# A change to a kernel

A Trainium2 kernel in raw Bass. Each change is traced through the code before it is run; then its result is given, and at the end why.

## The inputs

From the reference program:

~~~python
kernel_name = 'mk_flamingo_gated_d1_seqx_r4_81cfc3'
~~~

The reference program's inputs, by name, type and shape:

~~~text
x: float32 [16, 256, 512]
ctx_2048: float32 [16, 256, 512]
g_xattn: float32 [1]
g_ffn: float32 [1]
L0_xattn_Wi: float32 [1536, 16]
L0_xattn_bi: float32 [16]
L0_xattn_Wf: float32 [1536, 16]
L0_xattn_bf: float32 [16]
L0_xattn_ln_scale: float32 [512]
L0_ffn_input_ids: int32 [4, 256]
L0_ffn_gate_w: float32 [16, 512]
L0_ffn_gate_b: float32 [16]
L0_ffn_W1: float32 [16, 352, 512]
L0_ffn_W3: float32 [16, 352, 512]
L0_ffn_W2: float32 [16, 512, 352]
L0_ffn_Ws1: float32 [352, 512]
L0_ffn_Ws3: float32 [352, 512]
L0_ffn_Ws2: float32 [512, 352]
~~~

## The kernel

This version passes the check below. Parts that the changes do not touch are left out, as marked.

~~~python
from contextlib import ExitStack
import numpy as np
import concourse.bass as bass
from concourse import mybir
F32 = mybir.dt.float32
F32R = mybir.dt.float32r
BF16 = mybir.dt.bfloat16
U32 = mybir.dt.uint32
ACT = mybir.ActivationFunctionType
ALU = mybir.AluOpType
AX = mybir.AxisListType
P = 128
B, S, D = 16, 256, 512
NH, DH = 16, 32
# ... lines 15 to 19 left out
HB = B // 2
# ... lines 21 to 50 left out
def setup_stage(nc, g, d):
    with ExitStack() as ctx:
        a = Pools(nc, ctx)
        wkv = a.sb("wkv", [P, 2, DC, 2 * NH])
        loaded, const, ch = map(a.sem, ("s0_loaded", "s0_const", "s0_chain"))
# ... lines 56 to 93 left out
        def _(dve):
            dve.wait_ge(loaded, 16 * 3)
            nc.vector.tensor_tensor(g.wc[:, :, :], wkv[:, 0, :, :], wkv[:, 1, :, :], ALU.add).then_inc(ch, 1)
def norm_project_stage(nc, g, d, first):
    tag = "g" if first else "r"
    PAIRS = B // 2
    with ExitStack() as ctx:
# ... lines 101 to 110 left out
        chain, var_ready, rs_ready, xn_ready, turned, xt_ready, projected, part_ready, folded, kept = map(
            a.sem, [f"{tag}_{n}" for n in ("chain", "var_ready", "rs_ready", "xn_ready", "turned", "xt_ready",
                                           "projected", "part_ready", "folded", "kept")])
        if first:
# ... lines 115 to 119 left out
            emptied = a.sem("g_emptied")
            later_in = a.sem("g_later_in")
        else:
            emptied = xt_ready
# ... lines 124 to 127 left out
        def run(eng, step, drain, chain=None, per=0):
            for r in range(R0):
                step(0, r, False)
            with eng.Fori(0, LOOPS) as i:
                if chain:
                    chain.enter(i, per)
                for r in range(R0, R0 + 2):
                    step(i, r, False)
                if chain:
                    chain.leave(LOOPS)
# ... lines 138 to 181 left out
        def _(dve):
            ch = Chain(dve, chain)
            def measure(i, r):
# ... lines 185 to 195 left out
                ch.link(nc.vector.tensor_scalar(var[:, s, :], mv[:, s, :, 1], LN_EPS, None, ALU.add))
# ... lines 197 to 226 left out
        def _(pe):
            def turn(i, r):
                p, s = 2 * i + r, r % 2
                pe.wait_ge(xn_ready, p + 1)
                for k in range(2):
                    if r >= 1:
                        pe.wait_ge(emptied, 2 * p + k - 1)
# ... lines 234 to 276 left out
        def _(act):
# ... lines 278 to 280 left out
            def copy(i, r):
                p = 2 * i + r
                for k in range(2):
# ... lines 284 to 288 left out
                    if first:
                        nc.scalar.activation(g.qT_all[:, bass.ds(n * DC, DC), :], psT[k][:, :, :],
                                             ACT.Copy).then_inc(emptied, 1)
# ... lines 292 to 322 left out
def log1p_exp(nc, c, e, log_u, poly, mask):
    nc.vector.tensor_scalar(mask, e, SMALL_E, None, ALU.is_lt)
    c.link(nc.vector.tensor_scalar(poly, e, -0.25, 1.0 / 3.0, ALU.mult, ALU.add))
    c.link(nc.vector.tensor_tensor(poly, poly, e, ALU.mult))
    c.link(nc.vector.scalar_tensor_tensor(out=poly, in0=poly, scalar=0.5, in1=e, op0=ALU.subtract, op1=ALU.mult))
    c.link(nc.vector.scalar_tensor_tensor(out=poly, in0=poly, scalar=1.0, in1=e, op0=ALU.add, op1=ALU.mult))
    c.link(nc.vector.copy_predicated(log_u, mask.bitcast(U32), poly))
def gate_stage(nc, g, d):
    with ExitStack() as ctx:
# ... lines 332 to 343 left out
        chain, abs_ready, e_ready, exps_go, exps, ex_turned, saved = map(
            a.sem, ["gt_" + n for n in ("chain", "abs", "e", "exps_go", "exps", "ex_turned", "saved")])
        parts_ready, tanh_ready, part_made, rest_ready = map(a.sem, ("gt_parts", "gt_tanh", "gt_part_made", "gt_rest"))
# ... lines 347 to 349 left out
        def _(dve):
            c = Chain(dve, chain)
# ... lines 352 to 354 left out
            for k in range(2):
                dve.wait_ge(head_in[k], 16)
                last = nc.vector.tensor_scalar(f[:, k, :], head[:, k, 1, :], g.bias[:, 1:2], None, ALU.add)
# ... lines 358 to 364 left out
            for k in range(2):
                c.link(nc.vector.tensor_tensor_scan(F[:, k, :], ones[:, :], f[:, k, :], 0.0, ALU.mult, ALU.add))
                c.link(nc.vector.scalar_tensor_tensor(out=am[:, k, 0, :], in0=head[:, k, 0, :], scalar=g.bias[:, 0:1],
                                                      in1=F[:, k, :], op0=ALU.add, op1=ALU.subtract))
                c.link(nc.vector.tensor_tensor_scan(M[:, k, :], am[:, k, 0, :], am[:, k, 0, :], -3.0e38, ALU.max, ALU.max))
                nc.vector.tensor_scalar(am[:, k, 1, :], M[:, k, :], -1.0, None, ALU.mult)
                c.link(nc.vector.tensor_tensor(m[:, k, :], F[:, k, :], M[:, k, :], ALU.add))
                nc.vector.sem_inc(exps_go, 1)
                for q in range(3 if k == 1 else 0):
                    src = (am if q == 0 else rest)[:, k, :, :]
                    c.link(nc.vector.tensor_copy(parts[:, k, :, q, :], src))
                    if q < 2:
                        c.link(nc.vector.tensor_tensor(rest[:, k, :, :], src, parts[:, k, :, q, :], ALU.subtract))
            nc.vector.sem_inc(parts_ready, 1)
            for k in range(2):
                dve.wait_ge(ex_turned, k + 1)
                nc.vector.tensor_copy(g.tmE[:, :, k * P:(k + 1) * P], psE[k][:, :, :])
        @block.scalar
        def _(act):
            nc.scalar.activation(g.tanh[:, :], g.branch[:, :], ACT.Tanh).then_inc(tanh_ready, 1)
            act.wait_ge(abs_ready, 1)
            nc.scalar.activation(e[:, :, :], poly[:, :, :], ACT.Exp, scale=-1.0).then_inc(e_ready, 1)
            act.wait_ge(e_ready, 1)
            nc.scalar.activation(lu[:, :, :], e[:, :, :], ACT.Ln, bias=1.0).then_inc(e_ready, 1)
            for k in range(2):
                act.wait_ge(exps_go, k + 1)
                nc.scalar.activation(ex[:, k, 0, :], am[:, k, 0, 0:P], ACT.Exp, bias=am[:, k, 1, P - 1:P])
                nc.scalar.activation(ex[:, k, 1, :], am[:, k, 1, P:S], ACT.Exp, bias=M[:, k, P - 1:P])
                nc.scalar.activation(ex[:, k, 2:4, :].rearrange("p a t -> p (a t)"), m[:, k, :], ACT.Exp,
                                     scale=-1.0).then_inc(exps, 1)
                for q in range(3 if k == 0 else 0):
                    if q > 0:
                        act.wait_ge(rest_ready, q)
                    nc.scalar.activation(parts[:, 0, :, q, :], (am if q == 0 else rest)[:, 0, :, :],
                                         ACT.Copy).then_inc(part_made, 1)
        @block.tensor
        def _(pe):
            for k in range(2):
                pe.wait_ge(exps, k + 1)
                for n, q in enumerate((0, 2, 3)):
                    last = nc.tensor.transpose(psE[k][:, n, :], ex[:, k, q, :], g.ident[:, :])
                last.then_inc(ex_turned, 1)
        @block.gpsimd
        def _(pool):
            nc.gpsimd.memset(g.aml[:, :, :], 1.0)
            nc.gpsimd.memset(g.amr[:, :, :], 1.0)
            for q in range(2):
                pool.wait_ge(part_made, q + 1)
                nc.gpsimd.tensor_tensor(rest[:, 0, :, :], (am if q == 0 else rest)[:, 0, :, :], parts[:, 0, :, q, :],
                                        ALU.subtract).then_inc(rest_ready, 1)
        @block.sync
        def _(sp):
            for k in range(2):
                sp.dma_start(head[:, k, :, :], d.gt.rearrange("w b h t -> (b h) w t")[k * P:(k + 1) * P]).then_inc(head_in[k], 16)
            for k in range(2):
                sp.wait_ge(exps, k + 1)
                sp.dma_start(d.em.rearrange("b h t -> (b h) t")[k * P:(k + 1) * P], ex[:, k, 1, :]).then_inc(saved, 16)
                if k == 0:
                    sp.wait_ge(part_made, 3)
                else:
                    sp.wait_ge(parts_ready, 1)
                for w in range(2):
                    sp.dma_start(d.am[w].rearrange("q b h t -> (b h) q t")[k * P:(k + 1) * P], parts[:, k, w, :, :]).then_inc(saved, 16)
            sp.wait_ge(saved, 96)
def attention_stage(nc, g, d):
    with ExitStack() as ctx:
        a = Pools(nc, ctx)
        kT = [a.sb(f"kT{u}", [P, DC, S]) for u in range(2)]
        qst = [a.sb(f"qst{u}", [P, DC, S]) for u in range(2)]
        ctxs = [a.sb(f"ctxs{u}", [P, 2, D]) for u in range(2)]
        emb = a.sb("emb", [P, DC, P])
        qsc = a.sb("qsc", [P, DC, P])
        kkw = a.sb("kkw", [P, NH, DH])
        vals = a.sb("vals", [P, 2, NH, DH])
        aml, amr = g.aml, g.amr
        dec = [a.sb(f"dec{c}", [P, 4, 4, P]) for c in range(2)]
        state = a.sb("state", [P, DC, 4, DH])
        back_w = a.sb("back_w", [P, 4, DH + 1])
        outT = a.sb("outT", [P, DC, P])
        numc = [a.sb(f"numc{c}", [P, NH, DH]) for c in range(2)]
        sq = a.sb("sq", [P, NH, DH])
        sm = a.sb("sm", [P, 2, 5, NH])
        psQ = a.ps("psQ", [P, 4, 512])
# ... lines 448 to 457 stand in the diff
        kT_in = [a.sem(f"at_kT_in{u}") for u in range(2)]
        q_in = [a.sem(f"at_q_in{u}") for u in range(2)]
        am_in = [a.sem(f"at_am_in{c}") for c in range(2)]
        block = ctx.enter_context(nc.Block())
# ... lines 462 to 477 stand in the diff
            with eng.Fori(0, LOOPS) as i:
                if chain_obj:
                    chain_obj.enter(i, per)
                for r in range(R0, R0 + RPL):
                    step(i, r, False)
                if chain_obj:
                    chain_obj.leave(LOOPS)
            step(LOOPS, R0, True)
            drain(LOOPS, R0)
        def batch(i, r):
            return 2 * i + r // 2
        @block.sync
        def _(sp):
            def load_keys(b, u):
                sp.dma_start(kT[u][:, :, :], d.ctxT[bass.ds(b, 1)].rearrange("b (c p) t -> p (b c) t", p=P)).then_inc(kT_in[u], 16)
                sp.dma_start(qst[u][:, :, :], g.qT_all[:, bass.ds(b * DC, DC), :]).then_inc(q_in[u], 16)
            def load_ctx(b, u):
                sp.dma_start(ctxs[u][:, :, :], d.ctx[bass.ds(b, 1)].rearrange("b (c p) d -> p (b c) d", p=P)).then_inc(ctx_in[u], 16)
            def load_em(b):
                for k in range(4):
                    src = d.em[bass.ds(b, 1)].rearrange("b (g k) t -> k b g t", k=4)[k]
                    sp.dma_start(emb[32 * k:32 * k + 32, :, :], src.broadcast_to([32, DC, P])).then_inc(em_in, 16)
            def load_decay(b, c):
                lo = 32 * c
                sp.dma_start(aml[lo + 3:lo + 6, :, :], d.am[0][:, bass.ds(b, 1), :, c * P:(c + 1) * P].rearrange(
                    "q b h t -> q (b h) t")).then_inc(am_in[c], 16)
                sp.dma_start(amr[lo:lo + 3, :, :], d.am[1][:, bass.ds(b, 1), :, c * P:(c + 1) * P].rearrange(
                    "q b h t -> q (b h) t")).then_inc(am_in[c], 16)
            def decays_done(n):
                i, r = (0, n) if n < R0 else divmod(n - R0, RPL)
                return uses(i, r if n < R0 else r + R0, LAST2 + 1) + 1
            load_decay(0, 0)
            load_keys(0, 0)
            load_ctx(0, 0)
            load_decay(0, 1)
            load_em(0)
            load_ctx(1, 1)
            for b in range(1, B):
                if b >= 2:
                    sp.wait_ge(qk_done, 2 * b - 2)
                    sp.wait_ge(qsc_ready, b - 1)
                load_keys(b, b % 2)
                sp.wait_ge(filled, decays_done(2 * b - 2))
                load_decay(b, 0)
                sp.wait_ge(qsc_ready, b)
                load_em(b)
                if b + 1 < B:
                    sp.wait_ge(v_ready, 2 * b)
                    sp.wait_ge(kk_ready, b)
                    load_ctx(b + 1, (b + 1) % 2)
                sp.wait_ge(filled, decays_done(2 * b - 1))
                load_decay(b, 1)
        @block.tensor
        def _(pe):
            def ring_free(use):
                pe.wait_ge(emptied, use - 1)
            def decay(i, r, k, out):
                c = r % 2
                if k == 0:
                    pe.wait_ge(am_in[c], 64 * i + 32 * (r // 2 + 1))
                for gg in range(4):
                    h = 4 * gg + k
                    nc.tensor.matmul(out[:, gg * P:(gg + 1) * P], aml[32 * c:32 * c + 6, h, :], amr[32 * c:32 * c + 6, h, :],
                                     start=(gg == 0), stop=(gg == 3), skip_group_check=True)
                nc.tensor.matmul(out[:, :], g.identb[:, :], g.causal[:, :, :].rearrange("p a t -> p (a t)"), start=False,
                                 stop=True, skip_group_check=True).then_inc(filled, 1)
            def queries(i, r):
                n, u, c = 4 * i + r, (r // 2) % 2, r % 2
                if c == 0:
                    pe.wait_ge(kT_in[u], 16 * i + 16 * (r // 4 + 1))
                    pe.wait_ge(q_in[u], 16 * i + 16 * (r // 4 + 1))
                if r >= 1:
                    pe.wait_ge(c_done, 4 * n)
                for gg in range(4):
                    for k in range(4):
                        last = nc.tensor.matmul(psQ[:, k, gg * P:(gg + 1) * P], kT[u][32 * k:32 * k + 32, gg, c * P:(c + 1) * P],
                                                qst[u][32 * k:32 * k + 32, gg, c * P:(c + 1) * P], start=True, stop=True)
                last.then_inc(qk_done, 1)
            def values(i, r, out):
                b, c = batch(i, r), r % 2
                if c == 1:
                    pe.wait_ge(qsc_ready, b + 1)
                    for gg in range(4):
                        last = nc.tensor.matmul(out[:, gg * P:(gg + 1) * P], state[:, gg, :, :].rearrange("p h d -> p (h d)"),
                                                qsc[:, gg, :], start=(gg == 0), stop=False, skip_group_check=True)
                    last.then_inc(inter_done, 1)
                pe.wait_ge(v_ready, 2 * b + c + 1)
                for gg in range(4):
                    for k in range(4):
                        last = nc.tensor.matmul(out[32 * k:32 * k + 32, gg * P:(gg + 1) * P], vals[:, c, 4 * gg + k, :],
                                                dec[c][:, k, gg, :], start=(c == 0 and gg == 0), stop=True,
                                                skip_group_check=True)
                last.then_inc(filled, 1)
            def gather_state(i, r, out):
                b = batch(i, r)
                pe.wait_ge(kk_ready, b + 1)
                pe.wait_ge(v_ready, 2 * b + 1)
                for gg in range(4):
                    for k in range(4):
                        h = 4 * gg + k
                        last = nc.tensor.matmul(out[32 * k:32 * k + 32, gg * DH:(gg + 1) * DH], kkw[:, h, :],
                                                vals[:, 0, h, :], start=True, stop=True)
                last.then_inc(filled, 1)
            def back(i, r, out_use):
                n = 4 * i + r
                pe.wait_ge(emptied, out_use + 1)
                if r >= 1:
                    pe.wait_ge(o_taken, n)
                for gg in range(4):
                    at = (gg % 2) * 132
                    last = nc.tensor.matmul(psO[:, gg // 2, at:at + 132], outT[:, gg, :],
                                            back_w[:, :, :].rearrange("p k e -> p (k e)"), start=True, stop=True)
                last.then_inc(back_done, 1)
            def step(i, r, is_last):
                use = lambda j: uses(i, r, j)
                queries(i, r)
                for k in range(2):
                    ring_free(use(LAST2 + k))
                    decay(i, r, 2 + k, bank(r, LAST2 + k))
# ... lines 597 to 606 stand in the diff
                if r >= 1:
                    back(i, r - 1, use(OUT))
                if not is_last:
                    ring_free(use(next2(r) + 1))
# ... lines 611 to 619 stand in the diff
            run(pe, None, 0, step, drain)
        @block.scalar
        def _(act):
            def exps(r, k, use, src):
                act.wait_ge(filled, use + 1)
                nc.scalar.activation(dec[r % 2][:, k, :, :].rearrange("p a t -> p (a t)"), src[:, :],
                                     ACT.Exp).then_inc(emptied, 1)
            def keep_output(use, src):
                act.wait_ge(filled, use + 1)
                nc.scalar.activation(outT[:, :, :].rearrange("p c t -> p (c t)"), src[:, :], ACT.Copy).then_inc(emptied, 1)
            def keep_state(use, src):
                act.wait_ge(filled, use + 1)
                for k in range(4):
                    last = nc.scalar.activation(state[32 * k:32 * k + 32, :, k, :],
                                                src[32 * k:32 * k + 32, 0:DC * DH].rearrange("p (g e) -> p g e", e=DH),
                                                ACT.Copy, scale=SCALE)
                last.then_inc(emptied, 1)
            def square(i, r):
                n = 4 * i + r
                act.wait_ge(back_done, n + 1)
                if r >= 1:
                    act.wait_ge(red_done, n)
                o = psO[:, :, 0:264].rearrange("p a (h e) -> p a h e", e=DH + 1)[:, :, :, 0:DH]
                nc.scalar.activation(sq[:, :, :].rearrange("p (a h) d -> p a h d", a=2), o, ACT.Square).then_inc(sq_ready, 1)
            def step(i, r, is_last):
                use = lambda j: uses(i, r, j)
                for k in range(2):
# ... lines 647 to 662 stand in the diff
            act.wait_ge(state_zero, 1)
            run(act, None, 0, step, drain)
        @block.vector
        def _(dve):
            c_ = Chain(dve, chain)
            def tm(kind, i, r):
                return g.tmE[:, kind, bass.ds(batch(i, r) * NH, NH)].rearrange("p (a h) -> p a h", a=2)
            def weigh(i, r, k, use):
                n, c = 4 * i + r, r % 2
                dve.wait_ge(emptied, use + 1)
                if k == 0:
                    dve.wait_ge(qk_done, n + 1)
                dk = dec[c][:, k, :, :].rearrange("p a t -> p (a t)")
                nc.vector.scalar_tensor_tensor(out=dk, in0=psQ[:, k, :], scalar=SCALE, in1=dk,
                                               op0=ALU.mult, op1=ALU.mult).then_inc(c_done, 1)
            def take(i, r):
# ... lines 679 to 684 stand in the diff
                nc.vector.tensor_tensor(numc[c][:, :, :].rearrange("p (a h) d -> p a h d", a=2), o[:, :, :, 0:DH],
                                        g.coef[:, :].rearrange("p (a h d) -> p a h d", a=2, d=DH), ALU.mult)
                c_.link(nc.vector.scalar_tensor_tensor(out=half(0), in0=total, scalar=-1.0, in1=tm(1 + c, i, r),
                                                       op0=ALU.mult, op1=ALU.max))
                c_.link(nc.vector.tensor_tensor(half(1), total, half(0), ALU.max))
                nc.vector.sem_inc(o_taken, 1)
                c_.link(nc.vector.tensor_scalar(v[:, 1, :], v[:, 1, :], CELL_EPS, None, ALU.add))
                nc.vector.scalar_tensor_tensor(out=v[:, 2, :], in0=v[:, 1, :], scalar=CELL_EPS, in1=v[:, 1, :],
                                               op0=ALU.mult, op1=ALU.mult)
                c_.link(nc.vector.tensor_reduce(v[:, 3, :], sq[:, :, :], AX.X, ALU.add))
                nc.vector.sem_inc(red_done, 1)
                nc.vector.scalar_tensor_tensor(out=v[:, 4, :], in0=v[:, 3, :], scalar=1.0 / DH, in1=v[:, 2, :],
                                               op0=ALU.mult, op1=ALU.add).then_inc(ve_ready, 1)
            def residual(i, r):
# ... lines 699 to 705 stand in the diff
                    return uses(i, r, LAST2 + k - 2)
                return uses(i, r - 1, next2(r - 1) + k) if r > 0 else k
# ... lines 708 to 720 stand in the diff
        def _(pool):
            c_ = Chain(pool, pch)
            c_.link(nc.gpsimd.memset(back_w[:, :, :], -1.0 / DH))
            for pattern, base, sign, compare, fill in (
                    ([[-DH, 4], [-1, DH + 1]], 0, 1, ALU.not_equal, 1.0 - 1.0 / DH),
                    ([[-DH, 4], [0, DH + 1]], 0, 1, ALU.is_ge, 0.0),
                    ([[DH, 4], [0, DH + 1]], DH - 2, -1, ALU.is_ge, 0.0)):
                c_.link(nc.gpsimd.affine_select(out=back_w[:, :, :], in_=back_w[:, :, :], compare_op=compare, fill=fill,
                                                base=base, pattern=pattern, channel_multiplier=sign))
            c_.link(nc.gpsimd.memset(back_w[:, :, DH:DH + 1], 0.0))
            nc.gpsimd.affine_select(out=back_w[:, :, DH:DH + 1], in_=back_w[:, :, DH:DH + 1], compare_op=ALU.not_equal,
                                    fill=1.0, base=1 - DH, pattern=[[-DH, 4], [0, 1]],
                                    channel_multiplier=1).then_inc(weights_set, 1)
            c_.link(nc.gpsimd.memset(vals[:, :, :, DH - 1:DH], 1.0))
            def keys(i, r):
# ... lines 736 to 748 stand in the diff
                b, u = batch(i, r), (r // 2) % 2
                pool.wait_ge(q_in[u], 16 * i + 16 * (r // 4 + 1))
                pool.wait_ge(em_in, 128 * i + 64 * (r // 2 + 1))
                if r >= 2:
                    pool.wait_ge(inter_done, b)
                nc.gpsimd.tensor_tensor(qsc[:, :, :], qst[u][:, :, P:S], emb[:, :, :], ALU.mult).then_inc(qsc_ready, 1)
            def normalise(i, r):
                n = 4 * i + r
                v = sm[:, r % 2]
                pool.wait_ge(ve_ready, n + 1)
                c_.link(nc.gpsimd.tensor_tensor(v[:, 4, :], v[:, 4, :], g.neghalf[:, 0:NH], ALU.pow))
                nc.gpsimd.tensor_tensor(numc[r % 2][:, :, :], numc[r % 2][:, :, :],
                                        v[:, 4, :].rearrange("p (h o) -> p h o", o=1).broadcast_to([P, NH, DH]),
                                        ALU.mult).then_inc(t_ready, 1)
# ... lines 763 to 776 stand in the diff
        a = Pools(nc, ctx)
        ab, e, lu, mask, sp, score, sel, tmp, pos = [a.sb("rt_" + n, [P, NT, E]) for n in
                                                     ("ab", "e", "lu", "mask", "sp", "score", "sel", "tmp", "pos")]
        oh = a.sb("rt_oh", [P, 2, NT, E])
        chosen = a.sb("rt_chosen", [P, NT, E], BF16)
        tot, keep, upto = [a.sb("rt_" + n, [P, E, NT]) for n in ("tot", "keep", "upto")]
        top = a.sb("rt_top", [P, NT, 8])
        topi = a.sb("rt_topi", [P, NT, 8], U32)
        idx, gk, pk, ok, slot = [a.sb("rt_" + n, [P, 2, NT]) for n in ("idx", "gk", "pk", "ok", "slot")]
        den = a.sb("rt_den", [P, NT])
        ps_before = a.ps("rt_before", [P, NT, E])
        ps_total = a.ps("rt_total", [P, NT, E])
        chain, abs_ready, e_ready, sp_ready, score_ready, chosen_ready, counted = map(
            a.sem, ["rt_" + n for n in ("chain", "abs", "e_ready", "sp_ready", "score_ready", "chosen_ready", "counted")])
        w_high, gk_ready, pool_chain = a.sem("rt_w_high"), a.sem("rt_gk"), a.sem("rt_pool")
        picked = a.sb("rt_picked", [P, 2, NT, E])
        w_pieces = [(g.raw13[:, c, :], g.w13[0][:, c, :], g.w13[1][:, c, :]) for c in range(DC)]
        w_pieces += [(g.raw2[:, 0:FC - 1, :], g.w2[0][:, 0:FC - 1, :], g.w2[1][:, 0:FC - 1, :]),
                     tuple(w[0:FLAST, FC - 1, :] for w in (g.raw2, g.w2[0], g.w2[1]))]
        block = ctx.enter_context(nc.Block())
        @block.gpsimd
        def _(pool):
            for n, (whole, high, low) in enumerate(w_pieces):
                pool.wait_ge(w_high, n + 1)
                nc.gpsimd.tensor_tensor(low, whole, high.bitcast(F32), ALU.subtract)
            c = Chain(pool, pool_chain)
            pool.wait_ge(chosen_ready, 1)
            every = score[:, :, :].rearrange("p (o t) e -> p o t e", o=1).broadcast_to([P, 2, NT, E])
            c.link(nc.gpsimd.tensor_tensor(picked[:, :, :, :], every, oh[:, :, :, :], ALU.mult))
            n = E // 2
            while n > 1:
                c.link(nc.gpsimd.tensor_tensor(picked[:, :, :, 0:n], picked[:, :, :, 0:n], picked[:, :, :, n:2 * n], ALU.add))
                n //= 2
            nc.gpsimd.tensor_tensor(gk[:, :, :], picked[:, :, :, 0], picked[:, :, :, 1], ALU.add).then_inc(gk_ready, 1)
        @block.vector
        def _(dve):
            c = Chain(dve, chain)
            l = g.logits[:, :, :]
            nc.vector.scalar_tensor_tensor(out=ab[:, :, :], in0=l, scalar=-1.0, in1=l, op0=ALU.mult,
                                           op1=ALU.max).then_inc(abs_ready, 1)
            dve.wait_ge(e_ready, 2)
            log1p_exp(nc, c, e[:, :, :], lu[:, :, :], ab[:, :, :], mask[:, :, :])
            nc.vector.scalar_tensor_tensor(out=sp[:, :, :], in0=l, scalar=0.0, in1=lu[:, :, :], op0=ALU.max,
                                           op1=ALU.add).then_inc(sp_ready, 1)
            dve.wait_ge(score_ready, 1)
            bias = g.gate_b[:, :].rearrange("p (o e) -> p o e", o=1).broadcast_to([P, NT, E])
            c.link(nc.vector.tensor_tensor(sel[:, :, :], score[:, :, :], bias, ALU.add))
            for t in range(NT):
                last = nc.vector.max(top[:, t, :], sel[:, t, :])
            c.link(last)
            for t in range(NT):
                last = nc.vector.max_index(topi[:, t, :], top[:, t, :], sel[:, t, :])
            c.link(last)
            ids = g.eiota[:, :].rearrange("p (o e) -> p o e", o=1).broadcast_to([P, NT, E])
            for k in range(2):
                c.link(nc.vector.tensor_copy(idx[:, k, :], topi[:, :, k]))
                mine = idx[:, k, :].rearrange("p (t o) -> p t o", o=1).broadcast_to([P, NT, E])
                c.link(nc.vector.tensor_tensor(oh[:, k, :, :], ids, mine, ALU.is_equal))
            nc.vector.tensor_tensor(chosen[:, :, :], oh[:, 0, :, :], oh[:, 1, :, :], ALU.add).then_inc(chosen_ready, 1)
            c.link(nc.vector.memset(keep[:, :, :], 1.0))
            c.link(nc.vector.memset(keep[:, :, 0:1], 0.0))
            dve.wait_ge(counted, 1)
            c.link(nc.vector.tensor_copy(tot[:, :, :], ps_total[:, :, :].rearrange("p t e -> p e t")))
            flat = lambda x: x[:, :, :].rearrange("p e t -> p (e t)")
            c.link(nc.vector.tensor_tensor_scan(flat(upto), flat(keep), flat(tot), 0.0, ALU.mult, ALU.add))
            c.link(nc.vector.tensor_tensor(upto[:, :, :], upto[:, :, :], tot[:, :, :], ALU.subtract))
            c.link(nc.vector.tensor_tensor(pos[:, :, :], upto[:, :, :].rearrange("p e t -> p t e"), ps_before[:, :, :], ALU.add))
            for k in range(2):
                c.link(nc.vector.tensor_tensor(tmp[:, :, :], pos[:, :, :], oh[:, k, :, :], ALU.mult))
                c.link(nc.vector.tensor_reduce(pk[:, k, :], tmp[:, :, :], AX.X, ALU.add))
            c.link(nc.vector.tensor_scalar(ok[:, :, :], pk[:, :, :], float(CAP), None, ALU.is_lt))
            dve.wait_ge(gk_ready, 1)
            c.link(nc.vector.tensor_tensor(den[:, :], gk[:, 0, :], gk[:, 1, :], ALU.add))
            c.link(nc.vector.reciprocal(den[:, :], den[:, :]))
            c.link(nc.vector.tensor_tensor(gk[:, :, :], gk[:, :, :],
                                           den[:, :].rearrange("p (o t) -> p o t", o=1).broadcast_to([P, 2, NT]), ALU.mult))
            c.link(nc.vector.scalar_tensor_tensor(out=g.weight[:, :, :], in0=gk[:, :, :], scalar=g.tanh[:, 1:2],
                                                  in1=ok[:, :, :], op0=ALU.mult, op1=ALU.mult))
            c.link(nc.vector.scalar_tensor_tensor(out=slot[:, :, :], in0=idx[:, :, :], scalar=float(CAP), in1=pk[:, :, :],
                                                  op0=ALU.mult, op1=ALU.add))
            c.link(nc.vector.tensor_scalar(ok[:, :, :], ok[:, :, :], -NOWHERE, NOWHERE, ALU.mult, ALU.add))
            c.link(nc.vector.tensor_tensor(slot[:, :, :], slot[:, :, :], ok[:, :, :], ALU.add))
# ... lines 859 to 911 left out
def ffn_part(nc, g, d, b, a, kind, prev):
    shared, sending, collecting = kind != "experts", kind == "send", kind == "collect"
    COUNT = HB if shared else E
    FIRST = HB if collecting else 0
# ... lines 916 to 927 left out
    names += ["idx_ready", "hold", "chain", "done"] if collecting else []
# ... lines 929 to 939 left out
    def run(eng, step, chain=None, per=0):
        for r in range(R0):
            step(0, r, False)
        with eng.Fori(0, LOOPS) as i:
            if chain:
                chain.enter(i, per)
            for r in range(R0, R0 + 2):
                step(i, r, False)
            if chain:
                chain.leave(LOOPS)
# ... lines 950 to 960 left out
    def sync(sp, finish):
# ... lines 962 to 982 left out
        if shared:
            if sending:
                load_weights(sp, g, d, 0)
            if collecting:
# ... lines 987 to 990 left out
                def step(i, r, is_last):
                    q = 2 * i + r
                    if r >= 2:
                        leave(q + (FIRST - 2), 1, 2 * q - 1)
# ... lines 995 to 997 left out
                leave(q + (FIRST - 2), 1, 2 * q - 1)
                leave(q + (FIRST - 1), 1, 2 * q)
# ... lines 1000 to 1030 left out
    def tensor(pe, finish):
# ... lines 1032 to 1068 left out
        def back(i, r):
            q = 2 * i + r
            w, h = w2[wslot(r)], hs[r % 2]
            pe.wait_ge(s["hl_ready"], 3 * q + 3)
            if collecting:
                pe.wait_ge(s["wl2"], 2)
                pe.wait_ge(s["wh2"], 2)
            elif not sending:
                pe.wait_ge(s["wl2"], 2 * q + 2)
                pe.wait_ge(s["wh2"], 2 * q + 2)
            for j in range(2):
                if r >= 1:
                    pe.wait_ge(s["y_taken" if shared else "y_staged"], 2 * q - 1 + j)
                elif prev:
                    pe.wait_ge(prev.s["y_taken" if prev.shared else "y_staged"], 2 * prev.COUNT - 1 + j)
                for k in range(FC):
                    n = rows[k]
                    for p, (hp, wp) in enumerate(((0, 0), (0, 1), (1, 0))):
                        last = nc.tensor.matmul(psY[j][:, :], h[hp][0:n, k, j * P:(j + 1) * P], w[wp][0:n, k, :],
                                                start=(k == 0 and p == 0), stop=(k == FC - 1 and p == 2))
                last.then_inc(s["y_done"], 1)
# ... lines 1090 to 1094 left out
        def step(i, r, is_last):
# ... lines 1096 to 1100 left out
            if r >= 1:
                back(i, r - 1)
        run(pe, step)
        return lambda: back(END[0], END[1] - 1)
# ... lines 1105 to 1160 left out
    def vector(dve, finish):
        ch = Chain(dve, s["chain"]) if collecting else None
# ... lines 1163 to 1166 left out
        def fetch(i, r):
# ... lines 1168 to 1172 left out
            for j in range(2):
                last = normed(xrows[r % 2][:, j, :], 2 * q + (2 * FIRST + j))
# ... lines 1175 to 1197 left out
        def add(i, r):
            q = 2 * i + r
            for j in range(2):
                dve.wait_ge(s["y_done"], 2 * q + j + 1)
                x = row(2 * q + (2 * FIRST + j))
                nc.vector.scalar_tensor_tensor(out=x, in0=psY[j][:, :], scalar=g.tanh[:, 1:2], in1=x, op0=ALU.mult,
                                               op1=ALU.add).then_inc(s["y_taken"], 1)
# ... lines 1205 to 1213 left out
        def collect(b, k, n):
            dve.wait_ge(got_in[k], 64 * n)
            for e in range(2):
                for j in range(2):
                    x = row(2 * b + j)
                    last = nc.vector.scalar_tensor_tensor(out=x, in0=got[k][:, e, j, :],
                                                          scalar=g.weight[:, e, bass.ds(2 * b + j, 1)], in1=x,
                                                          op0=ALU.mult, op1=ALU.add)
# ... lines 1222 to 1224 left out
        if collecting:
            index(0, 0)
            index(FIRST, 1)
# ... lines 1228 to 1233 left out
        def step(i, r, is_last):
# ... lines 1235 to 1237 left out
            if collecting and r >= 2:
                dve.wait_ge(s["y_taken"], 2 * q - 2)
                collect(q + (FIRST - 2), 1, q - 1)
                index(q + (FIRST - 1), 1)
# ... lines 1242 to 1262 left out
            if collecting:
                collect(q, 0, q + 1)
                index(q + FIRST if is_last else q + 1, 0)
# ... lines 1266 to 1269 left out
            if shared and r >= 1:
                add(i, r - 1)
        def drain():
            i, r = END
            q = 2 * i + r
            if shared:
                add(i, r - 1)
            if collecting:
                dve.wait_ge(s["y_taken"], 2 * q)
                collect(q + (FIRST - 2), 1, q - 1)
                collect(q + (FIRST - 1), 0, q + 1)
# ... lines 1281 to 1344 left out
        send.after = experts
# ... lines 1346 to 1382 left out
            before = a.sb("before", [P, P], BF16)
# ... lines 1384 to 1464 left out
~~~

## The check

Each version is built for the chip and then run in the instruction-level simulator with its race detector on. The run must end, and the outputs must be finite and agree with the reference within bounds. A version can fail by a data race, a semaphore race, a deadlock, NaN or inf, wrong values, a read of memory that it has not written, or a refusal by the build. The simulator fills memory that was never written with NaN and refuses most reads of bytes that still belong to an earlier tile.

## Change 1, to the kernel above

~~~diff
--- before.py
+++ after.py
@@ -448,10 +448,10 @@
         ring = [a.ps(f"ring{k}", [P, 512]) for k in range(2)]
         psO = a.ps("psO", [P, 2, 512])
         (filled, emptied, v_ready, qk_done, c_done, inter_done, back_done, sq_ready, o_taken, red_done, ve_ready,
-         t_ready, kk_ready, qsc_ready, state_zero, weights_set, chain, pch) = map(
+         x_done, t_ready, kk_ready, qsc_ready, state_zero, weights_set, chain, pch) = map(
             a.sem, ["at_" + n for n in (
                 "filled", "emptied", "v_ready", "qk_done", "c_done", "inter_done", "back_done", "sq_ready", "o_taken",
-                "red_done", "ve_ready", "t_ready", "kk_ready", "qsc_ready", "state_zero", "weights_set", "chain",
+                "red_done", "ve_ready", "x_done", "t_ready", "kk_ready", "qsc_ready", "state_zero", "weights_set", "chain",
                 "pool")])
         ctx_in = [a.sem(f"at_ctx_in{u}") for u in range(2)]
         em_in = a.sem("at_em_in")
@@ -462,16 +462,14 @@
         R0, RPL, LOOPS = 3, 4, 7
         assert R0 + RPL * LOOPS + 1 == NT
         USES = 22
-        FIRST = (2, 7, 12, 18, 23, 29, 34)
+        FIRST = (2, 6, 12, 17, 23, 28, 34)
         LAST2, OUT, STATE = 0, 2, 3
         def next2(r):
-            return 4 - r % 2 if r > 0 else 3
+            return 3 + r % 2 if r > 0 else 2
         def bank(r, j):
             return ring[(FIRST[r] + j) % 2]
         def uses(i, r, j):
             return USES * i + FIRST[r] + j
-        def state_use(i, r):
-            return uses(i, r, STATE if r > 0 else STATE - 1)
         def run(eng, chain_obj, per, step, drain):
             for r in range(R0):
                 step(0, r, False)
@@ -597,10 +595,9 @@
                 if r >= 1:
                     ring_free(use(OUT))
                     values(i, r - 1, bank(r, OUT))
-                if r % 2 == 0:
-                    j = STATE if r > 0 else STATE - 1
-                    ring_free(use(j))
-                    gather_state(i, r, bank(r, j))
+                if r % 2 == 1:
+                    ring_free(use(STATE))
+                    gather_state(i, r, bank(r, STATE))
                 if not is_last:
                     ring_free(use(next2(r)))
                     decay(i, r + 1, 0, bank(r, next2(r)))
@@ -611,9 +608,9 @@
                     decay(i, r + 1, 1, bank(r, next2(r) + 1))
             def drain(i, r):
                 pe.wait_ge(c_done, 4 * NT)
-                ring_free(uses(i, r, OUT + 1))
-                values(i, r, bank(r, OUT + 1))
-                back(i, r, uses(i, r, OUT + 1))
+                pe.wait_ge(emptied, uses(i, r, STATE) + 1)
+                values(i, r, bank(r, STATE + 1))
+                back(i, r, uses(i, r, STATE + 1))
             for k in range(2):
                 decay(0, 0, k, ring[k])
             pe.wait_ge(weights_set, 1)
@@ -647,16 +644,15 @@
                     exps(r, 2 + k, use(LAST2 + k), bank(r, LAST2 + k))
                 if r >= 1:
                     keep_output(use(OUT), bank(r, OUT))
-                if r % 2 == 0:
-                    j = STATE if r > 0 else STATE - 1
-                    keep_state(use(j), bank(r, j))
+                if r % 2 == 1:
+                    keep_state(use(STATE), bank(r, STATE))
                 if not is_last:
                     for k in range(2):
                         exps(r + 1, k, use(next2(r) + k), bank(r, next2(r) + k))
                 if r >= 1:
                     square(i, r - 1)
             def drain(i, r):
-                keep_output(uses(i, r, OUT + 1), bank(r, OUT + 1))
+                keep_output(uses(i, r, STATE + 1), bank(r, STATE + 1))
                 square(i, r)
             for k in range(2):
                 exps(0, k, k, ring[k])
@@ -679,6 +675,8 @@
                 n, c = 4 * i + r, r % 2
                 v = sm[:, r % 2]
                 dve.wait_ge(sq_ready, n + 1)
+                if r >= 2:
+                    dve.wait_ge(x_done, n - 1)
                 o = psO[:, :, 0:264].rearrange("p a (h e) -> p a h e", e=DH + 1)
                 total = o[:, :, :, DH]
                 half = lambda k: v[:, k, :].rearrange("p (a h) -> p a h", a=2)
@@ -699,7 +697,8 @@
                 n = 4 * i + r
                 dve.wait_ge(t_ready, n + 1)
                 x = g.xres[:, bass.ds(n, 1), :].rearrange("p a d -> p (a d)")
-                nc.vector.tensor_tensor(x, x, numc[r % 2][:, :, :].rearrange("p h d -> p (h d)"), ALU.add)
+                nc.vector.tensor_tensor(x, x, numc[r % 2][:, :, :].rearrange("p h d -> p (h d)"),
+                                        ALU.add).then_inc(x_done, 1)
             nc.vector.memset(state[:, :, :, :], 0.0).then_inc(state_zero, 1)
             def decay_use(i, r, k):
                 if k >= 2:
@@ -708,13 +707,13 @@
             def step(i, r, is_last):
                 for k in range(4):
                     weigh(i, r, k, decay_use(i, r, k))
+                if r >= 1:
+                    take(i, r - 1)
                 if r >= 2:
                     residual(i, r - 2)
-                if r >= 1:
-                    take(i, r - 1)
             def drain(i, r):
+                take(i, r)
                 residual(i, r - 1)
-                take(i, r)
                 residual(i, r)
             run(dve, c_, 4 * 4, step, drain)
         @block.gpsimd
@@ -736,13 +735,15 @@
                 b, u = batch(i, r), (r // 2) % 2
                 pool.wait_ge(ctx_in[u], 16 * i + 16 * (r // 4 + 1))
                 if r >= 2:
-                    pool.wait_ge(emptied, state_use(i, r - 2) + 1)
+                    pool.wait_ge(filled, uses(i, r - 1, STATE) + 1)
                 kw = g.tmE[:, 0, bass.ds(b * NH, NH)].rearrange("p (h o) -> p h o", o=1).broadcast_to([P, NH, DH])
                 nc.gpsimd.tensor_tensor(kkw[:, :, :], ctxs[u][:, 0, :].rearrange("p (h d) -> p h d", d=DH), kw,
                                         ALU.mult).then_inc(kk_ready, 1)
             def lift_values(i, r, c):
                 b, u = batch(i, r), (r // 2) % 2
                 v = ctxs[u][:, c, :].rearrange("p (h d) -> p h d", d=DH)
+                if c == 1 and r >= 2:
+                    pool.wait_ge(filled, uses(i, r, OUT) + 1)
                 nc.gpsimd.tensor_tensor(vals[:, c, :, 0:DH - 1], v[:, :, 0:DH - 1],
                                         v[:, :, DH - 1:DH].broadcast_to([P, NH, DH - 1]), ALU.subtract).then_inc(v_ready, 1)
             def scale_queries(i, r):
@@ -763,14 +764,14 @@
             keys(0, 0)
             lift_values(0, 0, 0)
             def step(i, r, is_last):
-                if r >= 1:
-                    normalise(i, r - 1)
                 if r % 2 == 0:
                     lift_values(i, r, 1)
                     scale_queries(i, r)
                 elif not is_last:
                     keys(i, r + 1)
                     lift_values(i, r + 1, 0)
+                if r >= 1:
+                    normalise(i, r - 1)
             run(pool, c_, 4, step, normalise)
 def routing_stage(nc, g, d):
     with ExitStack() as ctx:
~~~

### Trace

1. The diff, in order.
 - Semaphore `x_done` is added in both the tuple and the name list.
 - `FIRST` and `next2` are renumbered (uses of `ring`), and `state_use` goes.
 - PE `gather_state` moves from even to odd `r`; PE `drain` waits differently and uses `STATE + 1`.
 - Act `keep_state` moves likewise, and its drain uses `STATE + 1`.
 - `take` gains a wait on `x_done`, and `residual` increments it.
 - DVE order becomes `take` then `residual`, in step and drain.
 - `keys` waits on `filled` instead of `emptied`, and `lift_values` gains a wait for c = 1.
 - Pool `normalise` moves to the end of the step.

2. Names. `x_done` follows `ve_ready` in both lists, so the mapping stays aligned. The printed users of `state_use` were `keys` only, and that line is rewritten. One semaphore is added; the total lies in parts left out, but the growth is one.

3. Use numbering. Initial decays take 0, 1.
 - Step 0: last two 2, 3; next 4, 5 (`next2(0)` = 2). `FIRST[1]` = 6.
 - Step 1: 6, 7; OUT 8; STATE 9; next 10, 11. `FIRST[2]` = 12.
 - Step 2: 12, 13; OUT 14; next 15, 16. `FIRST[3]` = 17.
 - r = 3: 17 to 22. r = 4: 23 to 27. r = 5: 28 to 33. r = 6: 34 to 38. The next r = 3 is 17 + 22 = 39.
 No gap or overlap; 22 is even, so bank parity holds over trips. The final step (7, 3) has 171, 172, OUT 173, STATE 174, and the drain has 175. PE and Act name the same uses in the same order.

4. `decay_use` for k < 2 gives `uses(i, r - 1, next2(r - 1) + k)`. At r = 1 that is 4, 5. At (1, 3) it is 22 + 15 + k = 37, 38, and the preceding step (0, 6) made 34 + 3 + k = 37, 38. DVE therefore waits for the right exps. `decays_done(n)` gives the count after the second last-two decay: for n = 1, 6 + 1 + 1 = 8, covering uses 0 to 7. The SP reloads of `aml`/`amr` stay guarded.

5. Is each ring bank free when written? `ring_free(use)` waits `emptied >= use - 1`, so use - 2, the same bank, is emptied. At STATE 9 it waits 8, covering use 7. In the drain the wait is `emptied >= 175`, covering 173 and more. The Trainium skill's PSUM page asks for guarding by bank, and every write has this wait.

6. Is `state` ready before `values` with c = 1 reads it? Batch 0: gathered in step 1 (use 9), read in step 2 at use 14 after `emptied >= 13`, which includes 9. Batch 15: gathered at 174 and read in the drain after `emptied >= 175`; a plain `ring_free(175)` would have waited only 174, but the printed wait covers 174 itself. The off-diagonal zeros come from the DVE memset, which Act awaits through `state_zero` before any `emptied`.

7. Can `keep_state` overwrite `state` under PE's earlier read? Batch 1 is stored in step 3 after `filled >= 21`; the read of batch 0's state was at use 14. The skill's TensorE page has MATMULs complete in program order, so that read is over.

8. `kkw` and `vals[:, 0]`. Pool at step 1 runs `keys(0, 2)`, waiting `filled >= uses(0, 1, STATE) + 1` = 10. That covers `gather_state` (use 9) and `values` with c = 0 (use 8), both readers of batch 0. `lift_values(.., 0)` follows that wait. At r' = 4 and 6 the waits are 22i + 21 and 22i + 32, the gathers of r = 3 and r = 5. The gather waits `kk_ready >= b + 1` and `v_ready >= 2b + 1`: for batch 15 these are 16 and 31, made at step 29.

9. `vals[:, 1]` lost the cover that the earlier `normalise` gave, since `ve_ready` implied `back` and so `values`. Is it still safe? At even r = 2 the new wait is `filled >= uses(0, 2, OUT) + 1` = 15, exactly `values` of n = 1. At r = 4 and 6 the waits are 22i + 26 and 22i + 37, again the OUT use reading n = r - 1. `qsc` keeps `inter_done >= b`.

10. `numc` and `sm` on DVE. Step order is take(0); take(1), residual(0); take(2), residual(1). `take(2)` rewrites `numc[0]` and `sm[:, 0]`. It waits `x_done >= 1`, reached by residual(0), which waited `t_ready >= 1`, incremented by Pool's last instruction of `normalise(0)`. So both residual(0)'s read and Pool's use are over. Middle trip i = 1, r - 1 = 2: n = 6, wait 5, residual(4) ran in step 6. Drain: take(31) waits 30; residual(29) ran in step 31. It writes `numc[1]`, while residual(30) then reads `numc[0]`. The self-wait is always on an earlier instruction, so DVE cannot block itself.

11. Chain counts. `take` still has four links and runs four times per trip, matching 16; `normalise` has one, matching 4. The order of `take` against `residual` does not alter them. The Chain class is left out.

12. Deadlock by order. In step s, Pool may wait for `filled` of OUT or STATE in PE's step s. PE gets there with `kk_ready` and `v_ready` from earlier Pool steps: values(2b) needs `v_ready` 2b + 1 from step 2b - 1, values(2b + 1) in step 2b + 2 needs the lift of step 2b. `normalise(s - 1)` awaits take(s - 1) in DVE step s, placed before residual(s - 2), which awaits Pool step s - 1. That take awaits `sq_ready`, from Act after PE's back(s - 1), which asks `o_taken` of take(s - 2), one DVE step earlier. No edge points forward.

13. SP in the same graph. Iteration b waits `qsc_ready >= b` and `v_ready >= 2b`, made in Pool step 2b - 2, then `decays_done(2b - 1)`, before the decay that PE wants in step 2b. `load_decay(b, 0)`, wanted at the end of PE step 2b - 1, precedes these waits. The later position of `normalise` leaves the lifts unblocked by DVE's same-step work. `ctxs` reload waits on the counts of batch b - 1, unchanged by the diff.

14. PSUM output and `outT`. `back` waits for `emptied` of its OUT use; in the drain 176, given by `keep_output` at 175. `outT` is rewritten only after the next `values` is filled, which follows the previous `back` on PE. `dec[(r + 1) % 2]` is rewritten after `keep_output`, whose `filled` closes the reading `values`.

15. Forecast. No fault is met on the printed lines. The riskiest new access is the overwrite of `vals[:, 1]` with `normalise` moved behind it, closed by `pool.wait_ge(filled, uses(i, r, OUT) + 1)`; next is the drain's read of `state`, closed by the wait for 175. The version should pass.

Verdict before the run: it passes the check (chance of passing: 93 in 100).

### Result

The version passed the check. It also gave the right result on a Trainium2 chip.

## Why change 1 passed

A near version failed with a data race:

~~~text
RaceCondition: Single-core race (core 0)
READ(state) without proper synchronization with prior op WRITE(state) which is Activation instruction #336, but this READ is only synchronized with Activation instructions through #335.
Prior Instruction I-2467 : ACT Activation wait:S[at_filled]>=175 out=[dt.float32@state_set:[[512, 32], [128, 4], [1, 32]]] in=[dt.float32@ring0_set:[[512, 32], [1, 128]], 0, 0.1767766952966369, 0] func=ActivationFunctionType.Copy 
[cut]
~~~

From that version to this one:

~~~diff
--- before.py
+++ after.py
@@ -609,5 +609,5 @@
             def drain(i, r):
                 pe.wait_ge(c_done, 4 * NT)
-                ring_free(uses(i, r, STATE + 1))
+                pe.wait_ge(emptied, uses(i, r, STATE) + 1)
                 values(i, r, bank(r, STATE + 1))
                 back(i, r, uses(i, r, STATE + 1))
~~~

The tightest place is the end. The last state gather now runs in the final odd step (i = 7, r = 3) as use 154 + 17 + 3 = 174, and the drain's `values` reads `state` at once for use 175. In every earlier batch another step's uses lie between: batch 0 is gathered at use 9 and read at use 14, where `ring_free` already asks `emptied >= 13`.

`ring_free(175)` asks only `emptied >= 174`, which frees the bank last held by use 173. `keep_state` for use 174 raises `emptied` to 175, so that wait does not cover its writes.

The near version had this line. Its message names `READ(state)` against an Activation write waiting `S[at_filled]>=175`, with input `ring0_set` and scale 0.1767766952966369: this is `keep_state` of use 174. The passing line, `pe.wait_ge(emptied, uses(i, r, STATE) + 1)`, waits for 175, raised by the last of the four copies. The rule comes from the code and the message: a wait sized for the ring bank, two uses back, does not order a read of data copied from the use just before.

The overwrite of `vals[:, 1]`, which the moved `normalise` no longer guards, is covered by `pool.wait_ge(filled, uses(i, r, OUT) + 1)`, and the reused `numc` and `sm` slots by `dve.wait_ge(x_done, n - 1)`.

The trace in hindsight. The forecast was right. Step 6 decided it: it found that "a plain `ring_free(175)` would have waited only 174", which is exactly the near version's line and race. Steps 8, 9 and 10 closed the other risks, with waits of 10, 15, 26 and 37 in the Pool and `x_done` values 1, 5 and 30, all of which recount correctly. Two side claims are false, without effect on the forecast. Step 6 says that Act awaits `state_zero` "before any `emptied`", but the two opening `exps(0, k, k, ring[k])` raise `emptied` to 2 before `act.wait_ge(state_zero, 1)`; only the later counts imply the memset, and the waits of 13 and 175 are such counts. Step 5 says that every write to the ring has the wait, but the two opening decays into `ring[0]` and `ring[1]` have none and need none, being the first uses of the banks in `attention_stage`. Step 2 rested on an untotalled semaphore count and step 11 on the left-out Chain class; the build and the simulator pass settle both for this version, and the right chip result agrees.

To carry over. When work moves later in a software-pipelined loop, recount the drain: a wait that frees a ring bank two uses back may be one short of covering the copied result that the drain reads next.
